# Retimed attention/expert schedule: three-bank score ring, single output bank, junk scratch folded into xT, later expert products

A Trainium2 kernel in raw Bass, reviewed for correctness before it was run.

## The reference

~~~python
import numpy as np
import jax
import jax.numpy as jnp
def _softmax(x, axis=-1):
    return jax.nn.softmax(x, axis=axis)
def _gelu(x):
    return jax.nn.gelu(x, approximate=True)
def _silu(x):
    return jax.nn.silu(x)
def _sigmoid(x):
    return jax.nn.sigmoid(x)
def _layernorm(x, axis=-1, eps=1e-05):
    m = jnp.mean(x, axis=axis, keepdims=True)
    v = jnp.var(x, axis=axis, keepdims=True)
    return (x - m) / jnp.sqrt(v + eps)
def _scatter_add(tgt, idx, src, axis=0):
    return tgt.at[idx].add(src)
def _segment_sum(src, seg, n):
    return jax.ops.segment_sum(src, seg, n)
kernel_name = 'mk_prb_d1_jaxref_r8_3ff0d7'
def setup_inputs(seed: int=0):
    np.random.seed(seed)
    _w = jnp.asarray
    def _L0_attn_setup():
        import jax, jax.numpy as jnp
        import numpy as np
        D_MODEL = 128
        N_HEADS = 16
        N_GROUPS = 4
        D_HEAD = D_MODEL // N_HEADS
        HPG = N_HEADS // N_GROUPS
        B, T = (2, 256)
        def _rope(x):
            t, d = (x.shape[2], x.shape[3])
            pos = jnp.arange(t, dtype=jnp.float32)[:, None]
            freq = jnp.exp(-(jnp.arange(0, d, 2, dtype=jnp.float32) / d) * jnp.log(jnp.float32(10000.0)))
            angle = pos * freq
            cos, sin = (jnp.cos(angle), jnp.sin(angle))
            xe, xo = (x[..., ::2], x[..., 1::2])
            re = xe * cos - xo * sin
            ro = xe * sin + xo * cos
            return jnp.stack([re, ro], axis=-1).reshape(x.shape)
        key = jax.random.key(seed)
        ks = jax.random.split(key, 10)
        s = 0.02
        return {'x': jax.random.normal(ks[0], (B, T, D_MODEL), dtype=jnp.float32), 'Wq': jax.random.normal(ks[1], (D_MODEL, D_MODEL), dtype=jnp.float32) * s, 'bq': jax.random.normal(ks[2], (D_MODEL,), dtype=jnp.float32) * s, 'Wk': jax.random.normal(ks[3], (D_MODEL, N_GROUPS * D_HEAD), dtype=jnp.float32) * s, 'bk': jax.random.normal(ks[4], (N_GROUPS * D_HEAD,), dtype=jnp.float32) * s, 'Wv': jax.random.normal(ks[5], (D_MODEL, N_GROUPS * D_HEAD), dtype=jnp.float32) * s, 'bv': jax.random.normal(ks[6], (N_GROUPS * D_HEAD,), dtype=jnp.float32) * s, 'Wo': jax.random.normal(ks[7], (D_MODEL, D_MODEL), dtype=jnp.float32) * s, 'bo': jax.random.normal(ks[8], (D_MODEL,), dtype=jnp.float32) * s}
    _L0_attn_in = _L0_attn_setup()
    def _L0_ffn_setup():
        import jax, jax.numpy as jnp
        import numpy as np
        B, S, H, DFF, E, K = (2, 256, 128, 256, 8, 2)
        def _moe(x, Wg, W1, b1, W2, b2, W3, b3):
            Bm, Sm, Hm = x.shape
            xt = x.reshape(-1, Hm)
            gout = xt @ Wg.T
            topv, topi = jax.lax.top_k(gout, K)
            w = jax.nn.softmax(topv, axis=-1)
            comb = jnp.einsum('tke,tk->te', jax.nn.one_hot(topi, E, dtype=x.dtype), w)
            g = jnp.einsum('th,efh->etf', xt, W1) + b1[:, None, :]
            v = jnp.einsum('th,efh->etf', xt, W2) + b2[:, None, :]
            h = jax.nn.silu(g) * v
            eo = jnp.einsum('etf,ehf->eth', h, W3) + b3[:, None, :]
            out = jnp.einsum('eth,te->th', eo, comb)
            return out.reshape(Bm, Sm, Hm)
        key = jax.random.key(seed)
        ks = jax.random.split(key, 8)
        sc_h = 1.0 / np.sqrt(H)
        sc_f = 1.0 / np.sqrt(DFF)
        x = jax.random.normal(ks[0], (B, S, H), dtype=jnp.float32)
        Wg = jax.random.uniform(ks[1], (E, H), jnp.float32, -sc_h, sc_h)
        W1 = jax.random.uniform(ks[2], (E, DFF, H), jnp.float32, -sc_h, sc_h)
        b1 = jax.random.uniform(ks[3], (E, DFF), jnp.float32, -sc_h, sc_h)
        W2 = jax.random.uniform(ks[4], (E, DFF, H), jnp.float32, -sc_h, sc_h)
        b2 = jax.random.uniform(ks[5], (E, DFF), jnp.float32, -sc_h, sc_h)
        W3 = jax.random.uniform(ks[6], (E, H, DFF), jnp.float32, -sc_f, sc_f)
        b3 = jax.random.uniform(ks[7], (E, H), jnp.float32, -sc_f, sc_f)
        return {'x': x, 'Wg': Wg, 'W1': W1, 'b1': b1, 'W2': W2, 'b2': b2, 'W3': W3, 'b3': b3}
    _L0_ffn_in = _L0_ffn_setup()
    _d = {'L0_attn_x': _L0_attn_in['x'], 'L0_attn_Wq': _L0_attn_in['Wq'], 'L0_attn_bq': _L0_attn_in['bq'], 'L0_attn_Wk': _L0_attn_in['Wk'], 'L0_attn_bk': _L0_attn_in['bk'], 'L0_attn_Wv': _L0_attn_in['Wv'], 'L0_attn_bv': _L0_attn_in['bv'], 'L0_attn_Wo': _L0_attn_in['Wo'], 'L0_attn_bo': _L0_attn_in['bo'], 'L0_ffn_Wg': _L0_ffn_in['Wg'], 'L0_ffn_W1': _L0_ffn_in['W1'], 'L0_ffn_b1': _L0_ffn_in['b1'], 'L0_ffn_W2': _L0_ffn_in['W2'], 'L0_ffn_b2': _L0_ffn_in['b2'], 'L0_ffn_W3': _L0_ffn_in['W3'], 'L0_ffn_b3': _L0_ffn_in['b3']}
    _x0 = _d['L0_attn_x']
    _d['L0_attn_x'] = jax.random.normal(jax.random.fold_in(jax.random.key(seed), 1), (2, 1024, 128), dtype=_x0.dtype)
    del _x0
    return _d
def reference(L0_attn_x, L0_attn_Wq, L0_attn_bq, L0_attn_Wk, L0_attn_bk, L0_attn_Wv, L0_attn_bv, L0_attn_Wo, L0_attn_bo, L0_ffn_Wg, L0_ffn_W1, L0_ffn_b1, L0_ffn_W2, L0_ffn_b2, L0_ffn_W3, L0_ffn_b3):
    def _L0_attn_ref(x, Wq, bq, Wk, bk, Wv, bv, Wo, bo):
        import jax, jax.numpy as jnp
        import numpy as np
        D_MODEL = 128
        N_HEADS = 16
        N_GROUPS = 4
        D_HEAD = D_MODEL // N_HEADS
        HPG = N_HEADS // N_GROUPS
        B, T = (2, 256)
        def _rope(x):
            t, d = (x.shape[2], x.shape[3])
            pos = jnp.arange(t, dtype=jnp.float32)[:, None]
            freq = jnp.exp(-(jnp.arange(0, d, 2, dtype=jnp.float32) / d) * jnp.log(jnp.float32(10000.0)))
            angle = pos * freq
            cos, sin = (jnp.cos(angle), jnp.sin(angle))
            xe, xo = (x[..., ::2], x[..., 1::2])
            re = xe * cos - xo * sin
            ro = xe * sin + xo * cos
            return jnp.stack([re, ro], axis=-1).reshape(x.shape)
        b, t, _ = x.shape
        q = (x @ Wq + bq).reshape(b, t, N_HEADS, D_HEAD).transpose(0, 2, 1, 3)
        k = (x @ Wk + bk).reshape(b, t, N_GROUPS, D_HEAD).transpose(0, 2, 1, 3)
        v = (x @ Wv + bv).reshape(b, t, N_GROUPS, D_HEAD).transpose(0, 2, 1, 3)
        k = jnp.repeat(k, HPG, axis=1)
        v = jnp.repeat(v, HPG, axis=1)
        q = _rope(q)
        k = _rope(k)
        scale = jnp.float32(np.sqrt(D_HEAD))
        scores = jnp.einsum('bhtd,bhsd->bhts', q, k) / scale
        causal = jnp.tril(jnp.ones((t, t), dtype=bool))
        scores = jnp.where(causal, scores, -jnp.inf)
        probs = jax.nn.softmax(scores, axis=-1)
        attn = jnp.einsum('bhts,bhsd->bhtd', probs, v)
        out = attn.transpose(0, 2, 1, 3).reshape(b, t, N_HEADS * D_HEAD)
        return out @ Wo + bo
    def _L0_ffn_ref(x, Wg, W1, b1, W2, b2, W3, b3):
        import jax, jax.numpy as jnp
        import numpy as np
        B, S, H, DFF, E, K = (2, 256, 128, 256, 8, 2)
        def _moe(x, Wg, W1, b1, W2, b2, W3, b3):
            Bm, Sm, Hm = x.shape
            xt = x.reshape(-1, Hm)
            gout = xt @ Wg.T
            topv, topi = jax.lax.top_k(gout, K)
            w = jax.nn.softmax(topv, axis=-1)
            comb = jnp.einsum('tke,tk->te', jax.nn.one_hot(topi, E, dtype=x.dtype), w)
            g = jnp.einsum('th,efh->etf', xt, W1) + b1[:, None, :]
            v = jnp.einsum('th,efh->etf', xt, W2) + b2[:, None, :]
            h = jax.nn.silu(g) * v
            eo = jnp.einsum('etf,ehf->eth', h, W3) + b3[:, None, :]
            out = jnp.einsum('eth,te->th', eo, comb)
            return out.reshape(Bm, Sm, Hm)
        return _moe(x, Wg, W1, b1, W2, b2, W3, b3)
    x = L0_attn_x
    xn = _layernorm(x, axis=-1)
    x = x + _L0_attn_ref(xn, L0_attn_Wq, L0_attn_bq, L0_attn_Wk, L0_attn_bk, L0_attn_Wv, L0_attn_bv, L0_attn_Wo, L0_attn_bo) + _L0_ffn_ref(xn, L0_ffn_Wg, L0_ffn_W1, L0_ffn_b1, L0_ffn_W2, L0_ffn_b2, L0_ffn_W3, L0_ffn_b3)
    return x
_drawn_inputs = setup_inputs
def setup_inputs(seed=0):
    import zlib
    import numpy as np
    out = dict(_drawn_inputs(seed))
    spreads = {}
    factors = {'L0_attn_Wq': 8.0,
     'L0_attn_bq': 8.0,
     'L0_attn_Wk': 8.0,
     'L0_attn_bk': 8.0,
     'L0_attn_Wv': 8.0,
     'L0_attn_bv': 8.0,
     'L0_attn_Wo': 8.0,
     'L0_attn_bo': 2.709,
     'L0_ffn_b1': 8.0,
     'L0_ffn_b2': 8.0,
     'L0_ffn_b3': 4.187}
    for name, (base, spread) in spreads.items():
        noise = np.random.default_rng([zlib.crc32(name.encode()), seed]).standard_normal(out[name].shape)
        drawn = base * np.exp(spread * noise) if base else spread * noise
        out[name] = jnp.asarray(drawn.astype(out[name].dtype))
    for name, factor in factors.items():
        out[name] = (out[name] * factor).astype(out[name].dtype)
    return out
~~~

## The kernel before

This version passed the check below.

Parts that the change does not touch are left out, as marked.

~~~python
from contextlib import ExitStack
import concourse.bass as bass
from concourse import mybir
ALU = mybir.AluOpType
ACT = mybir.ActivationFunctionType
F32 = mybir.dt.float32
F32R = mybir.dt.float32r
BF16 = mybir.dt.bfloat16
AX_X = mybir.AxisListType.X
P = 128
B, T, D = 2, 1024, 128
HEADS, GROUPS, DH = 16, 4, 8
HPG = HEADS // GROUPS
E, DFF = 8, 256
TB = T // P
NTB = B * TB
NG = B * GROUPS
EPS = 1e-5
MASKED = -1e30
PARTS = 3
M_ROW = PARTS * PARTS * DH
PACK = {}
# ... lines 23 to 27 left out
PACK_N = _at
CONST = {}
# ... lines 30 to 34 left out
CONST_N = _at
CONST_FIRST = CONST["cosq"][0]
UNITS = 36
STEPS = 10
STEP_PARTS = [
# ... lines 40 to 50 left out
P_UNITS = []
STEP_LAST_UNIT = []
STEP_OF_UNIT = []
# ... lines 54 to 70 left out
HAS_DIAGONAL = [any(t0 == j * P for j, t0, n in parts) for parts in STEP_PARTS]
MASKS = sum(HAS_DIAGONAL)
S_UNITS = []
for _h in range(HPG):
    for _i in (3, 4, 5, 6, 7):
        S_UNITS.append([(_h, _i, 0, 512, 0)])
    S_UNITS.append([(_h, 7, 512, 512, 0)])
    S_UNITS.append([(_h, 0, 0, 128, 0), (_h, 2, 0, 384, 128)])
    S_UNITS.append([(_h, 4, 512, 128, 0), (_h, 6, 512, 384, 128)])
    S_UNITS.append([(_h, 1, 0, 256, 0), (_h, 5, 512, 256, 256)])
assert len(S_UNITS) == UNITS
RING_PER_GROUP = UNITS + 3
CHUNKS = 8
CHUNK = B * T // CHUNKS
POSITIONS = 40
PV_AT = {6: 0, 10: 1, 12: 2, 16: 3, 20: 4, 24: 5, 28: 6, 32: 7, 36: 8, 38: 9}
EVAC_AT = {14: 0, 38: 1}
OT_AT = {17: 0, 39: 1}
M_AT = 33
MOE_ITEMS = []
for _c in range(CHUNKS):
    MOE_ITEMS += [(_c, "up0"), (_c, "up1")] + ([(_c - 1, "down")] if _c else [])
MOE_ITEMS.append((CHUNKS - 1, "down"))
MOE_INDEX = {_item: _i for _i, _item in enumerate(MOE_ITEMS)}
def _spread(first, last, n):
    at = {}
    span = last - first + 1
    for i in range(n):
        at.setdefault(first + i * span // n, []).append(i)
    return at
S_AT = _spread(5, 31, UNITS)
MOE_AT = {}
for _i, _item in enumerate(MOE_ITEMS):
    MOE_AT.setdefault(_i * (POSITIONS - 3) // (len(MOE_ITEMS) - 1), []).append(_item)
SPLIT_AT = {3: 0, 9: 1, 15: 2, 21: 3}
QUARTER = 2 * DFF // 4
def up_count(c, f):
    return 2 * c + f + 1
TAIL_AT = {0: [("comb", 0, 0)], 2: [("comb", 0, 1)], 4: [("comb", 0, 2)], 6: [("comb", 0, 3)], 8: [("turn", 0, 0)],
           10: [("turn", 0, 1)], 12: [("project", 0, 0)], 14: [("project", 0, 1)], 20: [("turn", 1, 0)],
           23: [("project", 1, 0)]}
TAIL_END = [("turn", 1, 1), ("project", 1, 1)]
TAIL_INDEX = {}
_i = 0
for _p in range(POSITIONS):
    for _w in TAIL_AT.get(_p, []) + ([("outputs", 1, OT_AT[_p])] if _p in OT_AT else []):
        TAIL_INDEX[_w] = _i
        _i += 1
# ... lines 119 to 121 left out
def attention_and_experts(nc, x, pack, const, wa, wd, zrow, out):
    q_dram = nc.dram_tensor("q_parts", (NG, PARTS, DH, HPG * T), BF16).ap()
    k_dram = nc.dram_tensor("k_parts", (NG, PARTS, DH, T), BF16).ap()
    with ExitStack() as ctx:
        def sb(name, shape, dt=F32):
            return ctx.enter_context(nc.sbuf_tensor(name, shape, dt))
        def sem(name):
            return ctx.enter_context(nc.semaphore(name))
        pk = sb("pk", [P, PACK_N])
        cn = sb("cn", [P, CONST_N])
        xs = sb("xs", [P, NTB, D])
        acc = sb("acc", [P, NTB, D])
        stats = sb("stats", [P, NTB, 6])
        meanvar = sb("meanvar", [P, NTB, 2])
        rstd = sb("rstd", [P, NTB])
        deviation = sb("deviation", [P, NTB])
        xT = sb("xT", [P, B * T])
        xh = sb("xh", [P, B * T], F32R)
        xl = sb("xl", [P, B * T], F32R)
        q_part = sb("q_part", [P, PARTS, T], BF16)
        krope_a = sb("krope_a", [P, 512])
        krope_b = sb("krope_b", [P, 512])
        k_part = sb("k_part", [P, PARTS, 512], BF16)
        qs = sb("qs", [P, 2, HPG * T], BF16)
        ks = sb("ks", [P, 2, T], BF16)
        vt = sb("vt", [P, NG, TB, 32])
        vcur = sb("vcur", [P, 2, TB, 32])
        pt = sb("pt", [P, 4, HPG * 512])
        rope_a, rope_b = pt[:, 3, 0:T], pt[:, 3, T:2 * T]
        junk = sb("junk", [P, 4, 512])
        mx = sb("mx", [P, HPG, TB])
        mx_a = sb("mx_a", [P, HPG, 4])
        mx_b = sb("mx_b", [P, HPG, 4])
        mrow = sb("mrow", [HPG * TB, PARTS, P], BF16)
        mres = sb("mres", [HPG * TB, 2, P])
        o_t = sb("o_t", [P, 2, 512])
        rl = sb("rl", [P, 2, 16])
        on = sb("on", [P, TB, NG // 2, 2 * HPG * DH])
        xn = sb("xn", [P, NTB, D])
        on_t = xn[:, :, :].rearrange("p (b i) c -> p b i c", b=B)
# ... lines 162 to 166 left out
        comb_t = sb("comb_t", [E, B * T])
        w_raw = sb("w_raw", [P, 2, 2 * DFF + 4])
        w_h = sb("w_h", [P, 2, 2 * DFF], F32R)
        w_l = sb("w_l", [P, 2, 2 * DFF], F32R)
        w_down = sb("w_down", [P, 2, 2 * D])
        half_b1 = sb("half_b1", [P, 2, 2])
        th = sb("th", [P, 2, 2, CHUNK])
        zz = sb("zz", [P, 2, CHUNK])
        h_part = sb("h_part", [P, 2, CHUNK])
        hh = sb("hh", [P, 2, 2, CHUNK])
        bank = [ctx.enter_context(nc.psum_tensor(f"bank{i}", [P, 512], F32)) for i in range(8)]
        p_bank = bank[0:2]
        r_bank = bank[2:4]
        o_bank = bank[4:6]
        m_bank = bank[6:8]
        def pkc(name, rows=P):
            a, b = PACK[name]
            return pk[0:rows, a:b]
        def cnc(name):
            a, b = CONST[name]
            return cn[:, a:b]
        ident = cnc("ident")
        x_loaded = [sem(f"x_loaded{b}") for b in range(B)]
        pack_loaded = sem("pack_loaded")
# ... lines 191 to 223 left out
        pv_step = sem("pv_step")
        o_copied = sem("o_copied")
        r_full = sem("r_full")
        r_free = sem("r_free")
        mx_done = sem("mx_done")
        mrow_done = sem("mrow_done")
        up_made = sem("up_made")
        act_made = sem("act_made")
        factor_made = sem("factor_made")
        h_begun = sem("h_begun")
        h_made = sem("h_made")
        down_made = sem("down_made")
        acc_added = sem("acc_added")
        stored = sem("stored")
        P_CREDIT, R_CREDIT, PT_CREDIT, O_CREDIT, ACC_CREDIT = 2, 2, 4, 2, 2
        waited = sem("waited")
        STACK_DMAS = PARTS * PARTS + PARTS + 1
        block = ctx.enter_context(nc.Block())
        def wait_apart(eng, semaphore, value):
            eng.wait_ge(semaphore, value)
            eng.sem_inc(waited, 1)
        @block.sync
        def _(sp):
            def load_stack(m, par):
# ... lines 248 to 266 left out
            def group(n, half, experts):
                sp.wait_ge(exp_done, n * UNITS + P_CREDIT)
                load_stack(n + 1, 1 - half)
                sp.wait_ge(pv_step, n * STEPS + PT_CREDIT)
                load_v(n + 1, 1 - half)
                if experts:
                    sp.wait_ge(acc_added, n * CHUNKS + CHUNKS + ACC_CREDIT)
                    load_expert(n + 2, half)
                load_maxima(n + 1, 1 - half)
# ... lines 276 to 308 left out
            for b in range(B):
                for i in range(2):
                    sp.wait_ge(r_free, NG * RING_PER_GROUP + TAIL_INDEX["project", b, i] + 1 + R_CREDIT)
                    sp.dma_start(out[b, 512 * i:512 * (i + 1)].rearrange("(i p) c -> p i c", p=P),
                                 acc[:, TB * b + 4 * i:TB * b + 4 * i + 4, :]).then_inc(stored, 16)
            sp.wait_ge(stored, 16 * B * 2)
        @block.gpsimd
        def _(pool):
            def split_expert(m, par, turn):
                wait_apart(pool, w_loaded[par], 32 * (turn + 1))
                pool.tensor_copy(w_h[:, par, :], w_raw[:, par, 0:2 * DFF]).then_inc(w_split, 1)
                pool.tensor_scalar(half_b1[:, par, :], w_raw[:, par, 2 * DFF:2 * DFF + 2], 0.5, None, ALU.mult)\
                    .then_inc(w_split, 1)
# ... lines 322 to 324 left out
                pool.tensor_tensor(w_l[:, par, :], w_raw[:, par, 0:2 * DFF], w_h[:, par, :].bitcast(F32),
                                   ALU.subtract).then_inc(w_split, 1)
            def mask(n, half, s):
                wait_apart(pool, exp_done, n * UNITS + STEP_LAST_UNIT[s] + 1 + P_CREDIT)
                width = sum(w for _, _, w in STEP_PARTS[s])
                c = 0
                for _, _, w in STEP_PARTS[s]:
                    v = pt[:, (half * STEPS + s) % 4, 0:HPG * width].rearrange("p (h c) -> p h c", h=HPG)[:, :, c:c + P]
                    ins = pool.affine_select(out=v, in_=v, compare_op=ALU.is_ge, fill=0.0, base=0,
                                             pattern=[[0, HPG], [1, P]], channel_multiplier=-1)
                    c += w
                ins.then_inc(mask_done, 1)
            def expert_h(m, c, f):
                h = hh[:, c % 2, f, :]
                pool.wait_ge(factor_made, m * 2 * CHUNKS + up_count(c, f))
                pool.tensor_tensor(h_part[:, f, :], th[:, c % 2, f, :], h, ALU.mult).then_inc(h_begun, 1)
                pool.wait_ge(h_begun, m * 2 * CHUNKS + up_count(c, f))
                pool.tensor_tensor(h, h_part[:, f, :], h, ALU.add).then_inc(h_made, 1)
            def group(n, half, front, k=None):
                for pos in range(POSITIONS):
                    for s in range(STEPS):
                        if STEP_LAST_UNIT[s] == pos and HAS_DIAGONAL[s]:
                            mask(n, half, s)
                    if front:
                        for c, kind in MOE_AT.get(pos, []):
                            if kind != "down":
                                expert_h(n + 1, c, int(kind[2]))
                    if k is not None and pos == 12:
                        split_expert(n + 2, half, k + 1)
            pool.memset(qs[:, :, :].bitcast(F32), 0.0).then_inc(cleared, 1)
            pool.memset(ks[:, :, :].bitcast(F32), 0.0).then_inc(cleared, 1)
            pool.memset(vt[:, :, :, :], 0.0).then_inc(cleared, 1)
            pool.wait_ge(cleared, 3)
            pool.memset(vt[:, :, :, DH:DH + 1], 1.0).then_inc(cleared, 1)
            for b in range(B):
                pool.wait_ge(x_loaded[b], 16)
            pool.wait_ge(pack_loaded, 16)
            pool.tensor_tensor(acc[:, :, :], xs[:, :, :], pkc("bo").unsqueeze(1).to_broadcast([P, NTB, D]), ALU.add)\
                .then_inc(acc_begun, 1)
            for i in range(4):
                pool.wait_ge(xh_done, i + 1)
                pool.tensor_tensor(xl[:, 512 * i:512 * (i + 1)], xT[:, 512 * i:512 * (i + 1)],
                                   xh[:, 512 * i:512 * (i + 1)].bitcast(F32), ALU.subtract).then_inc(xl_done, 1)
            pool.wait_ge(comb_done, 1)
# ... lines 369 to 379 left out
        def _(act):
            def exp_unit(n, half, u):
                s = STEP_OF_UNIT[u]
                first = STEP_LAST_UNIT[s - 1] + 1 if s else 0
                if u == first:
                    act.wait_ge(pv_step, n * STEPS + s + 1)
                act.wait_ge(p_full, n * UNITS + u + 1)
                at = (u - first) * 512
                nc.scalar.activation(pt[:, (half * STEPS + s) % 4, at:at + 512], p_bank[u % 2][:, :], ACT.Exp)\
                    .then_inc(exp_done, 1)
            def expert_act(m, par, c, f):
                act.wait_ge(up_made, m * 2 * CHUNKS + 2 * c + f + 1)
                src = m_bank[MOE_INDEX[c, f"up{f}"] % 2][:, 0:CHUNK]
                nc.scalar.activation(th[:, c % 2, f, :], src, ACT.Tanh, bias=half_b1[:, par, f:f + 1], scale=0.5)
                nc.scalar.activation(zz[:, f, :], src, ACT.Identity, bias=half_b1[:, par, f:f + 1], scale=0.5)\
                    .then_inc(act_made, 1)
            def copy_outputs(n, x):
                act.wait_ge(pv_step, n * STEPS + (3, STEPS)[x] + PT_CREDIT)
                nc.scalar.copy(o_t[:, x, :], o_bank[x][:, :]).then_inc(o_copied, 1)
            def group(n, half, front):
                for pos in range(POSITIONS):
                    if pos < UNITS:
                        exp_unit(n, half, pos)
                    if front:
                        for c, kind in MOE_AT.get(pos, []):
                            if kind != "down":
                                expert_act(n + 1, 1 - half, c, int(kind[2]))
                    if pos in EVAC_AT:
                        copy_outputs(n, EVAC_AT[pos])
            act.dma_start(cn[:, 0:CONST_FIRST], const[:, 0:CONST_FIRST]).then_inc(const_loaded, 16)
            act.dma_start(cn[:, CONST_FIRST:CONST_N], const[:, CONST_FIRST:CONST_N]).then_inc(tables_loaded, 16)
            act.sem_inc(exp_done, P_CREDIT)
            act.sem_inc(o_copied, O_CREDIT)
            for b in range(B):
                act.wait_ge(var_due, b + 1)
                nc.scalar.activation(deviation[:, TB * b:TB * (b + 1)], rstd[:, TB * b:TB * (b + 1)], ACT.Sqrt)\
                    .then_inc(deviation_done, 1)
            for i in range(4):
                act.wait_ge(xT_made, i + 1)
                nc.scalar.copy(xT[:, 512 * i:512 * (i + 1)], bank[i][:, :]).then_inc(xT_done, 1)
            for i in range(3):
                for a in range(PARTS):
                    act.wait_ge(part_due, 3 * i + a + 1)
                    src, dst = (krope_a, k_part[:, a, :]) if i == 0 else (rope_a, q_part[:, a, :])
                    if i == 2 and a == 0:
                        act.wait_ge(q_stored[0], 16 * GROUPS * PARTS)
                    nc.scalar.copy(dst, src[:, :]).then_inc(part_done, 1)
                if i == 1:
                    act.wait_ge(gate_due, 1)
# ... lines 429 to 432 left out
            with act.Fori(0, NG // 2 - 1) as k:
                for half in range(2):
                    group(2 * k + half, half, True)
            group(NG - 2, 0, True)
            group(NG - 1, 1, False)
        @block.vector
        def _(dve):
            steps = [0]
            def link(ins):
                ins.then_inc(own, 1)
                steps[0] += 1
                dve.wait_ge(own, steps[0])
            ring = {}
            def score_unit(m, u, r):
                wait_apart(dve, r_full, m_ring(m) + r + 1)
                b = ring_bank(m, r)
                pieces = S_UNITS[u]
                for n, (h, i, s0, w, c) in enumerate(pieces):
                    src = r_bank[b][:, c:c + w]
                    if i < 4:
                        dst = mx[:, h, i:i + 1]
                    else:
                        dst = (mx_b if s0 else mx_a)[:, h, i - 4:i - 3]
                    if s0 + w == (i + 1) * P:
                        ins = dve.tensor_tensor_reduce(junk[:, 2 * b + n, 0:w], src, cnc("mask")[:, 512 - w:512],
                                                       1.0, MASKED, ALU.add, ALU.max, dst)
                    else:
                        ins = dve.tensor_reduce(dst, src, AX_X, ALU.max)
                ins.then_inc(r_free, 1)
            def m_ring(m):
                return m * RING_PER_GROUP
            half_of = [0]
            def ring_bank(m, r):
                return (half_of[0] * RING_PER_GROUP + r) % 2
            def group_maxima(m):
                dve.wait_ge(r_free, m_ring(m) + ring["last_score"] + 1 + R_CREDIT)
                dve.tensor_tensor(mx[:, :, 4:8], mx_a[:, :, :], mx_b[:, :, :], ALU.max).then_inc(mx_done, 1)
            def maxima_rows(m, r, taken=1):
                dve.wait_ge(r_full, m_ring(m) + r + 1)
                src = r_bank[ring_bank(m, r)][0:HPG * TB, 0:P]
                base = 3 * m
                dve.tensor_copy(mrow[:, 0, :], src).then_inc(mstep, 1)
                dve.wait_ge(mstep, base + 1)
                dve.tensor_tensor(mres[:, 0, :], src, mrow[:, 0, :], ALU.subtract).then_inc(r_free, taken)
                dve.wait_ge(r_free, m_ring(m) + r + taken + R_CREDIT)
                dve.tensor_copy(mrow[:, 1, :], mres[:, 0, :]).then_inc(mstep, 1)
                dve.wait_ge(mstep, base + 2)
                dve.tensor_tensor(mres[:, 1, :], mres[:, 0, :], mrow[:, 1, :], ALU.subtract).then_inc(mstep, 1)
                dve.wait_ge(mstep, base + 3)
                dve.tensor_copy(mrow[:, 2, :], mres[:, 1, :]).then_inc(mrow_done, 1)
            mstep = sem("mstep")
            rlstep = sem("rlstep")
            def outputs(m, r, n, k, half, x):
                dve.wait_ge(r_full, m_ring(m) + r + 1)
                src = r_bank[ring_bank(m, r)][:, :].rearrange("p (i h c) -> p i h c", i=4, h=HPG)
                flat = r_bank[ring_bank(m, r)][:, :].rearrange("p (q c) -> p q c", c=32)
                dve.reciprocal(rl[:, x, :], flat[:, :, DH]).then_inc(rlstep, 1)
                dve.wait_ge(rlstep, 2 * n + x + 1)
                dst = on[:, 4 * x:4 * x + 4, bass.ds(k, 1), 32 * half:32 * half + 32]
                dst = dst.rearrange("p i o (h d) -> p (i o) h d", h=HPG)
                inv = rl[:, x, :].rearrange("p (i h) -> p i h", i=4).unsqueeze(3).to_broadcast([P, 4, HPG, DH])
                dve.tensor_tensor(dst, src[:, :, :, 0:DH], inv, ALU.mult).then_inc(r_free, 1)
            def expert_factor(m, par, c, f):
                dve.wait_ge(act_made, m * 2 * CHUNKS + up_count(c, f))
                dve.scalar_tensor_tensor(out=hh[:, c % 2, f, :],
                                         in0=m_bank[MOE_INDEX[c, f"up{f}"] % 2][:, CHUNK:2 * CHUNK],
                                         scalar=w_raw[:, par, 2 * DFF + 2 + f:2 * DFF + 3 + f], in1=zz[:, f, :],
                                         op0=ALU.add, op1=ALU.mult).then_inc(factor_made, 1)
            def expert_add(m, par, c):
                dve.wait_ge(down_made, m * CHUNKS + c + 1)
                for i in range(2):
                    t = 2 * c + i
                    ins = dve.scalar_tensor_tensor(out=acc[:, t, :], in0=m_bank[MOE_INDEX[c, "down"] % 2][:, D * i:D * (i + 1)],
                                                   scalar=comb_cur[:, par, t:t + 1], in1=acc[:, t, :],
                                                   op0=ALU.mult, op1=ALU.add)
                ins.then_inc(acc_added, 1)
            def moe(m, par, items):
                for c, kind in items:
                    if kind == "down":
                        expert_add(m, par, c)
                    else:
                        expert_factor(m, par, c, int(kind[2]))
            def due(pos):
                return ([w for w in MOE_AT.get(pos - 2, []) if w[1] != "down"]
                        + [w for w in MOE_AT.get(pos - 1, []) if w[1] == "down"])
            def group(n, k, half, front):
                m = n + 1
                half_of[0] = 1 - half if front else 0
                r = 0
                for pos in range(POSITIONS):
                    if front:
                        moe(m, 1 - half, due(pos))
                    if front:
                        for u in S_AT.get(pos, []):
                            score_unit(m, u, r)
                            ring["last_score"] = r
                            r += 1
# ... lines 530 to 542 left out
            for b in range(B):
# ... lines 544 to 554 left out
                for i in range(lo, hi):
                    ins = dve.tensor_scalar(xn[:, i, :], xs[:, i, :], meanvar[:, i, 0:1], rstd[:, i:i + 1],
                                            ALU.subtract, ALU.mult)
                ins.then_inc(xn_done, 1)
            dve.wait_ge(pack_loaded, 16)
            dve.wait_ge(const_loaded, 16)
# ... lines 561 to 575 left out
            def q_of(b):
                if b:
                    dve.wait_ge(part_done, 6)
                for c in range(2):
                    ins = rope(rope_a[:, 512 * c:512 * (c + 1)], rope_b[:, 512 * c:512 * (c + 1)], q_made,
                               2 * b + c + 1, bank[4 + c], bank[6 + c], "bq", "bqr",
                               cnc("cosq")[:, 512 * c:512 * (c + 1)], cnc("sinq")[:, 512 * c:512 * (c + 1)])
                    ins.then_inc(q_taken, 1)
                dve.wait_ge(q_taken, 2 * b + 2)
                parts(1 + b, rope_a, rope_b, q_part)
            q_of(0)
            for b in range(B):
# ... lines 588 to 591 left out
                for g in range(GROUPS):
                    ins = dve.tensor_tensor(vt[:, GROUPS * b + g, :, 0:DH], src[:, :, DH * g:DH * (g + 1)],
                                            pkc("bv")[:, DH * g:DH * (g + 1)].unsqueeze(1).to_broadcast([P, TB, DH]),
                                            ALU.add)
                dve.tensor_copy(gate[:, TB * b:TB * (b + 1), :], src[:, :, 32:40]).then_inc(v_made, 1)
            dve.wait_ge(v_made, 2)
            def col(i):
# ... lines 599 to 617 left out
            dve.tensor_tensor(gtmp[:, 0], gtmp[:, 1], col(0), ALU.mult)
            link(dve.tensor_tensor(gtmp[:, 4], gtmp[:, 2], col(1), ALU.mult))
            dve.tensor_tensor(comb[:, :, :].rearrange("p e i -> p i e"), gtmp[:, 0], gtmp[:, 4], ALU.add)\
                .then_inc(comb_done, 1)
            for i in range(4):
                dve.wait_ge(xT_done, i + 1)
                dve.tensor_copy(xh[:, 512 * i:512 * (i + 1)], xT[:, 512 * i:512 * (i + 1)]).then_inc(xh_done, 1)
            q_of(1)
            dve.wait_ge(acc_begun, 1)
            half_of[0] = 0
            r = 0
            moe_at = _spread(0, UNITS - 1, len(MOE_ITEMS))
            for u in range(UNITS):
                score_unit(0, u, r)
                ring["last_score"] = r
                r += 1
                if u >= 2:
                    moe(0, 0, [MOE_ITEMS[i] for i in moe_at.get(u - 2, [])])
            group_maxima(0)
            for u in (UNITS - 2, UNITS - 1):
                moe(0, 0, [MOE_ITEMS[i] for i in moe_at.get(u, [])])
            maxima_rows(0, r, RING_PER_GROUP - UNITS)
            with dve.Fori(0, NG // 2 - 1) as k:
                for half in range(2):
                    group(2 * k + half, k, half, True)
            group(NG - 2, NG // 2 - 1, 0, True)
            def tail(r, what):
                kind, b, i = what
                dve.wait_ge(r_full, m_ring(NG) + r + 1)
                src = r_bank[ring_bank(NG, r)]
                if kind == "comb":
                    ins = dve.tensor_copy(comb_t[:, 512 * i:512 * (i + 1)], src[0:E, :])
                elif kind == "turn":
                    ins = dve.tensor_copy(on_t[:, b, 4 * i:4 * i + 4, :].rearrange("p i c -> p (i c)"), src[:, :])
                else:
                    dst = acc[:, TB * b + 4 * i:TB * b + 4 * i + 4, :].rearrange("p i c -> p (i c)")
                    ins = dve.tensor_tensor(dst, dst, src[:, :], ALU.add)
                ins.then_inc(r_free, 1)
            m = NG
            half_of[0] = 0
            r = 0
            for pos in range(POSITIONS):
                for what in TAIL_AT.get(pos, []):
                    tail(r, what)
                    r += 1
                if pos in OT_AT:
                    outputs(m, r, NG - 1, NG // 2 - 1, 1, OT_AT[pos])
                    r += 1
            for what in TAIL_END:
                tail(r, what)
                r += 1
        @block.tensor
        def _(pe):
            half_of = [0]
            def ring_fill(m, r):
                pe.wait_ge(r_free, m * RING_PER_GROUP + r + 1)
                return r_bank[(half_of[0] * RING_PER_GROUP + r) % 2]
            def score_unit(m, par, u, r):
                if u == 0:
                    pe.wait_ge(stack_loaded, 16 * STACK_DMAS * (m + 1))
                dst = ring_fill(m, r)
                for h, i, s0, w, c in S_UNITS[u]:
                    q0 = h * T + i * P
                    mm = pe.matmul(dst[:, c:c + w], qs[:, par, q0:q0 + P], ks[:, par, s0:s0 + w], start=True,
                                   stop=True)
                mm.then_inc(r_full, 1)
            def turn_maxima(m, r, made=1):
                dst = ring_fill(m, r)
                pe.wait_ge(mx_done, m + 1)
                pe.transpose(dst[0:HPG * TB, 0:P], mx[:, :, :].rearrange("p h i -> p (h i)"), ident)\
                    .then_inc(r_full, made)
            def prob_unit(n, par, u):
                if u == 0:
                    pe.wait_ge(m_loaded, 16 * PARTS * (n + 1))
                pe.wait_ge(exp_done, n * UNITS + u + 1)
                for h, j, t0, w, c in P_UNITS[u]:
                    mm = pe.matmul(p_bank[u % 2][:, c:c + w], ks[:, par, j * P:(j + 1) * P],
                                   qs[:, par, h * T + t0:h * T + t0 + w], start=True, stop=True)
                mm.then_inc(p_full, 1)
            def pv(n, par, s):
                x = 0 if s < 3 else 1
                if s == 0:
                    pe.wait_ge(v_loaded, 16 * (n + 1))
                if s in (0, 3):
                    pe.wait_ge(o_copied, 2 * n + x + 1)
                pe.wait_ge(exp_done, n * UNITS + STEP_LAST_UNIT[s] + 1 + P_CREDIT)
                if HAS_DIAGONAL[s]:
                    pe.wait_ge(mask_done, n * MASKS + sum(HAS_DIAGONAL[:s + 1]))
                parts = STEP_PARTS[s]
                width = sum(w for _, _, w in parts)
                c = 0
                for j, t0, w in parts:
                    for h in range(HPG):
                        at = h * width + c
                        mm = pe.matmul(o_bank[x][32 * h:32 * (h + 1), t0 - 512 * x:t0 - 512 * x + w],
                                       vcur[:, par, j, :], pt[:, (par * STEPS + s) % 4, at:at + w],
                                       start=(s in (0, 3)), stop=(s in (2, STEPS - 1)), skip_group_check=True)
                    c += w
                mm.then_inc(pv_step, 1)
            def turn_outputs(m, r, n, x):
                dst = ring_fill(m, r)
                pe.wait_ge(o_copied, 2 * n + x + 1 + O_CREDIT)
                for i in range(4):
                    mm = pe.transpose(dst[:, P * i:P * (i + 1)], o_t[:, x, P * i:P * (i + 1)], ident)
                mm.then_inc(r_full, 1)
            def free_bank(m, c, kind):
                i = MOE_INDEX[c, kind]
                if i >= 2:
                    before, what = MOE_ITEMS[i - 2]
                    if what == "down":
                        pe.wait_ge(acc_added, m * CHUNKS + before + 1 + ACC_CREDIT)
                    else:
                        pe.wait_ge(factor_made, m * 2 * CHUNKS + up_count(before, int(what[2])))
                else:
                    pe.wait_ge(acc_added, m * CHUNKS + i - 1 + ACC_CREDIT)
                return m_bank[i % 2]
            def moe(m, par, items):
                for c, kind in items:
                    if kind != "down":
# ... lines 737 to 741 left out
                        for i in range(2):
                            w = slice(DFF * i + P * f, DFF * i + P * (f + 1))
                            for a, (wt, xt) in enumerate(((w_h, xh), (w_h, xl), (w_l, xh))):
                                mm = pe.matmul(dst[:, CHUNK * i:CHUNK * (i + 1)], wt[:, par, w], xt[:, tok],
                                               start=(a == 0), stop=(a == 2))
                        mm.then_inc(up_made, 1)
                    else:
                        pe.wait_ge(h_made, m * 2 * CHUNKS + up_count(c, 1))
                        dst = free_bank(m, c, kind)
                        for i in range(2):
                            for f in range(2):
                                mm = pe.matmul(dst[:, D * i:D * (i + 1)], hh[:, c % 2, f, P * i:P * (i + 1)],
                                               w_down[:, par, D * f:D * (f + 1)], start=(f == 0), stop=(f == 1))
                        mm.then_inc(down_made, 1)
            def group(n, half, front):
                m = n + 1
                half_of[0] = 1 - half if front else 0
                r = 0
                for pos in range(POSITIONS):
                    if pos < UNITS:
                        prob_unit(n, half, pos)
                    if front:
                        for u in S_AT.get(pos, []):
                            score_unit(m, 1 - half, u, r)
                            r += 1
                        if pos == M_AT:
                            turn_maxima(m, r)
                            r += 1
                        moe(m, 1 - half, MOE_AT.get(pos, []))
                    else:
                        for what in TAIL_AT.get(pos, []):
                            tail(r, what)
                            r += 1
# ... lines 775 to 783 left out
            def tail(r, what):
                kind, b, i = what
                dst = ring_fill(NG, r)
                def taken(*w):
                    pe.wait_ge(r_free, NG * RING_PER_GROUP + TAIL_INDEX[w] + 1 + R_CREDIT)
                if kind == "turn" and b == 1:
                    taken("outputs", 1, i)
                if kind == "project":
                    taken("turn", b, i)
                for j in range(4):
# ... lines 794 to 798 left out
                    else:
                        t = TB * b + 4 * i + j
                        pe.matmul(part, on_t[:, b, 4 * i + j, :], pkc("Wo"), start=True, stop=False)
                        mm = pe.matmul(part, comb_t[:, P * t:P * (t + 1)], pkc("b3", E), start=False, stop=True)
                mm.then_inc(r_full, 1)
            pe.sem_inc(pv_step, PT_CREDIT)
            pe.wait_ge(const_loaded, 16)
            for i in range(4):
                pe.wait_ge(xn_done, i // 2 + 1)
                for j in range(4):
                    mm = pe.transpose(bank[i][:, P * j:P * (j + 1)], xn[:, 4 * i + j, :], ident)
                mm.then_inc(xT_made, 1)
            pe.wait_ge(pack_loaded, 16)
            def q_of(b):
                for c in range(2):
# ... lines 814 to 818 left out
                    pe.matmul(bank[4 + c][:, :], pkc("Wq"), tok, start=True, stop=True)
                    pe.matmul(bank[6 + c][:, :], pkc("Wqr"), tok, start=True, stop=True).then_inc(q_made, 1)
            q_of(0)
            pe.wait_ge(xT_done, 4)
            for i, w in ((0, "Wk"), (1, "Wkr")):
                for c in range(4):
                    mm = pe.matmul(bank[i][32 * c:32 * (c + 1), :], pkc(w), xT[:, 512 * c:512 * (c + 1)], start=True,
                                   stop=True)
            mm.then_inc(k_made, 1)
            for b in range(B):
                for j in range(TB):
                    t = TB * b + j
                    mm = pe.matmul(bank[2 + b][:, 40 * j:40 * (j + 1)], xT[:, P * t:P * (t + 1)], pkc("Wvg"),
                                   start=True, stop=True)
                mm.then_inc(vg_made, 1)
            q_of(1)
            pe.wait_ge(v_made, 2)
# ... lines 836 to 849 left out
def _tables():
# ... lines 851 to 856 left out
    sin = np.repeat(np.sin(angle), 2, axis=1).T * np.tile(np.array([-1, 1], np.float32), DH // 2)[:, None]
    scale = np.float32(1) / np.sqrt(np.float32(DH))
    c[:, slice(*CONST["cosq"])] = np.tile(cos, (HEADS, 1)) * scale
    c[:, slice(*CONST["sinq"])] = np.tile(sin, (HEADS, 1)) * scale
    for name, t in (("cosk", cos), ("sink", sin)):
        halves = [np.tile(t[:, 512 * (i % 2):512 * (i % 2) + 512], (GROUPS, 1)) for i in range(4)]
# ... lines 863 to 869 left out
def kernel(**inputs):
# ... lines 871 to 878 left out
    wide = {"Wq": a["Wq"], "Wqr": a["Wq"][:, swap], "Wk": a["Wk"], "Wkr": a["Wk"][:, swap[:32]],
            "Wvg": np.concatenate([a["Wv"], a["Wg"].T], axis=1), "bq": a["bq"][:, None], "bqr": a["bq"][swap][:, None],
            "bk": np.tile(a["bk"], 4)[:, None], "bkr": np.tile(a["bk"][swap[:32]], 4)[:, None],
            "bv": np.tile(a["bv"][None], (P, 1)), "Wo": a["Wo"], "bo": np.tile(a["bo"][None], (P, 1))}
# ... lines 883 to 894 left out
    args = [nc.dram_tensor(n, v.shape, _mybir.dt.from_np(v.dtype), kind="ExternalInput").ap()
            for n, v in arrays.items()]
    args.append(nc.dram_tensor("out_x", (B, T, D), F32, kind="ExternalOutput").ap())
# ... lines 898 to 900 left out
~~~

## The change

The change tightens the per-group software pipeline. Probability units are packed into 34 positions, score units start at position 1, and the value matmuls, evacuations and output turns move earlier to match. The score/turn ring grows from two PSUM banks to three so that the tensor engine can run further ahead of the vector engine. The bank for this comes from attention outputs, which now share one bank because their two halves are never accumulated at once. The write-only scratch of the masked maxima moves into `xT`, which is dead by then, and the Pool products run two positions later, when their factors are ready.

~~~diff
--- before.py
+++ after.py
@@ -82,11 +82,11 @@
 RING_PER_GROUP = UNITS + 3
 CHUNKS = 8
 CHUNK = B * T // CHUNKS
 POSITIONS = 40
-PV_AT = {6: 0, 10: 1, 12: 2, 16: 3, 20: 4, 24: 5, 28: 6, 32: 7, 36: 8, 38: 9}
-EVAC_AT = {14: 0, 38: 1}
-OT_AT = {17: 0, 39: 1}
+PV_AT = {5: 0, 9: 1, 11: 2, 15: 3, 19: 4, 22: 5, 26: 6, 30: 7, 33: 8, 35: 9}
+EVAC_AT = {12: 0, 36: 1}
+OT_AT = {14: 0, 38: 1}
 M_AT = 33
 MOE_ITEMS = []
 for _c in range(CHUNKS):
     MOE_ITEMS += [(_c, "up0"), (_c, "up1")] + ([(_c - 1, "down")] if _c else [])
@@ -97,14 +97,14 @@
     span = last - first + 1
     for i in range(n):
         at.setdefault(first + i * span // n, []).append(i)
     return at
-S_AT = _spread(5, 31, UNITS)
+S_AT = _spread(1, 31, UNITS)
+P_AT = _spread(0, 33, UNITS)
 MOE_AT = {}
 for _i, _item in enumerate(MOE_ITEMS):
     MOE_AT.setdefault(_i * (POSITIONS - 3) // (len(MOE_ITEMS) - 1), []).append(_item)
-SPLIT_AT = {3: 0, 9: 1, 15: 2, 21: 3}
-QUARTER = 2 * DFF // 4
+H_LATER = 2
 def up_count(c, f):
     return 2 * c + f + 1
 TAIL_AT = {0: [("comb", 0, 0)], 2: [("comb", 0, 1)], 4: [("comb", 0, 2)], 6: [("comb", 0, 3)], 8: [("turn", 0, 0)],
            10: [("turn", 0, 1)], 12: [("project", 0, 0)], 14: [("project", 0, 1)], 20: [("turn", 1, 0)],
@@ -135,8 +135,9 @@
         meanvar = sb("meanvar", [P, NTB, 2])
         rstd = sb("rstd", [P, NTB])
         deviation = sb("deviation", [P, NTB])
         xT = sb("xT", [P, B * T])
+        junk = xT[:, :].rearrange("p (n c) -> p n c", c=512)
         xh = sb("xh", [P, B * T], F32R)
         xl = sb("xl", [P, B * T], F32R)
         q_part = sb("q_part", [P, PARTS, T], BF16)
         krope_a = sb("krope_a", [P, 512])
@@ -147,9 +148,8 @@
         vt = sb("vt", [P, NG, TB, 32])
         vcur = sb("vcur", [P, 2, TB, 32])
         pt = sb("pt", [P, 4, HPG * 512])
         rope_a, rope_b = pt[:, 3, 0:T], pt[:, 3, T:2 * T]
-        junk = sb("junk", [P, 4, 512])
         mx = sb("mx", [P, HPG, TB])
         mx_a = sb("mx_a", [P, HPG, 4])
         mx_b = sb("mx_b", [P, HPG, 4])
         mrow = sb("mrow", [HPG * TB, PARTS, P], BF16)
@@ -175,10 +175,10 @@
         h_part = sb("h_part", [P, 2, CHUNK])
         hh = sb("hh", [P, 2, 2, CHUNK])
         bank = [ctx.enter_context(nc.psum_tensor(f"bank{i}", [P, 512], F32)) for i in range(8)]
         p_bank = bank[0:2]
-        r_bank = bank[2:4]
-        o_bank = bank[4:6]
+        r_bank = bank[2:5]
+        o_bank = bank[5]
         m_bank = bank[6:8]
         def pkc(name, rows=P):
             a, b = PACK[name]
             return pk[0:rows, a:b]
@@ -234,9 +234,9 @@
         h_made = sem("h_made")
         down_made = sem("down_made")
         acc_added = sem("acc_added")
         stored = sem("stored")
-        P_CREDIT, R_CREDIT, PT_CREDIT, O_CREDIT, ACC_CREDIT = 2, 2, 4, 2, 2
+        P_CREDIT, R_CREDIT, PT_CREDIT, O_CREDIT, ACC_CREDIT = 2, 3, 4, 1, 2
         waited = sem("waited")
         STACK_DMAS = PARTS * PARTS + PARTS + 1
         block = ctx.enter_context(nc.Block())
         def wait_apart(eng, semaphore, value):
@@ -342,16 +342,19 @@
                 pool.tensor_tensor(h, h_part[:, f, :], h, ALU.add).then_inc(h_made, 1)
             def group(n, half, front, k=None):
                 for pos in range(POSITIONS):
                     for s in range(STEPS):
-                        if STEP_LAST_UNIT[s] == pos and HAS_DIAGONAL[s]:
+                        if STEP_LAST_UNIT[s] in P_AT.get(pos, []) and HAS_DIAGONAL[s]:
                             mask(n, half, s)
                     if front:
-                        for c, kind in MOE_AT.get(pos, []):
+                        for c, kind in MOE_AT.get(pos - H_LATER, []):
                             if kind != "down":
                                 expert_h(n + 1, c, int(kind[2]))
                     if k is not None and pos == 12:
                         split_expert(n + 2, half, k + 1)
+                if front:
+                    for pos in range(POSITIONS - H_LATER, POSITIONS):
+                        assert all(kind == "down" for c, kind in MOE_AT.get(pos, []))
             pool.memset(qs[:, :, :].bitcast(F32), 0.0).then_inc(cleared, 1)
             pool.memset(ks[:, :, :].bitcast(F32), 0.0).then_inc(cleared, 1)
             pool.memset(vt[:, :, :, :], 0.0).then_inc(cleared, 1)
             pool.wait_ge(cleared, 3)
@@ -394,13 +397,13 @@
                 nc.scalar.activation(zz[:, f, :], src, ACT.Identity, bias=half_b1[:, par, f:f + 1], scale=0.5)\
                     .then_inc(act_made, 1)
             def copy_outputs(n, x):
                 act.wait_ge(pv_step, n * STEPS + (3, STEPS)[x] + PT_CREDIT)
-                nc.scalar.copy(o_t[:, x, :], o_bank[x][:, :]).then_inc(o_copied, 1)
+                nc.scalar.copy(o_t[:, x, :], o_bank[:, :]).then_inc(o_copied, 1)
             def group(n, half, front):
                 for pos in range(POSITIONS):
-                    if pos < UNITS:
-                        exp_unit(n, half, pos)
+                    for u in P_AT.get(pos, []):
+                        exp_unit(n, half, u)
                     if front:
                         for c, kind in MOE_AT.get(pos, []):
                             if kind != "down":
                                 expert_act(n + 1, 1 - half, c, int(kind[2]))
@@ -444,33 +447,30 @@
                 dve.wait_ge(own, steps[0])
             ring = {}
             def score_unit(m, u, r):
                 wait_apart(dve, r_full, m_ring(m) + r + 1)
-                b = ring_bank(m, r)
+                b = r_bank[r % len(r_bank)]
                 pieces = S_UNITS[u]
                 for n, (h, i, s0, w, c) in enumerate(pieces):
-                    src = r_bank[b][:, c:c + w]
+                    src = b[:, c:c + w]
                     if i < 4:
                         dst = mx[:, h, i:i + 1]
                     else:
                         dst = (mx_b if s0 else mx_a)[:, h, i - 4:i - 3]
                     if s0 + w == (i + 1) * P:
-                        ins = dve.tensor_tensor_reduce(junk[:, 2 * b + n, 0:w], src, cnc("mask")[:, 512 - w:512],
+                        ins = dve.tensor_tensor_reduce(junk[:, 2 * (r % 2) + n, 0:w], src, cnc("mask")[:, 512 - w:512],
                                                        1.0, MASKED, ALU.add, ALU.max, dst)
                     else:
                         ins = dve.tensor_reduce(dst, src, AX_X, ALU.max)
                 ins.then_inc(r_free, 1)
             def m_ring(m):
                 return m * RING_PER_GROUP
-            half_of = [0]
-            def ring_bank(m, r):
-                return (half_of[0] * RING_PER_GROUP + r) % 2
             def group_maxima(m):
                 dve.wait_ge(r_free, m_ring(m) + ring["last_score"] + 1 + R_CREDIT)
                 dve.tensor_tensor(mx[:, :, 4:8], mx_a[:, :, :], mx_b[:, :, :], ALU.max).then_inc(mx_done, 1)
             def maxima_rows(m, r, taken=1):
                 dve.wait_ge(r_full, m_ring(m) + r + 1)
-                src = r_bank[ring_bank(m, r)][0:HPG * TB, 0:P]
+                src = r_bank[r % len(r_bank)][0:HPG * TB, 0:P]
                 base = 3 * m
                 dve.tensor_copy(mrow[:, 0, :], src).then_inc(mstep, 1)
                 dve.wait_ge(mstep, base + 1)
                 dve.tensor_tensor(mres[:, 0, :], src, mrow[:, 0, :], ALU.subtract).then_inc(r_free, taken)
@@ -483,10 +483,10 @@
             mstep = sem("mstep")
             rlstep = sem("rlstep")
             def outputs(m, r, n, k, half, x):
                 dve.wait_ge(r_full, m_ring(m) + r + 1)
-                src = r_bank[ring_bank(m, r)][:, :].rearrange("p (i h c) -> p i h c", i=4, h=HPG)
-                flat = r_bank[ring_bank(m, r)][:, :].rearrange("p (q c) -> p q c", c=32)
+                src = r_bank[r % len(r_bank)][:, :].rearrange("p (i h c) -> p i h c", i=4, h=HPG)
+                flat = r_bank[r % len(r_bank)][:, :].rearrange("p (q c) -> p q c", c=32)
                 dve.reciprocal(rl[:, x, :], flat[:, :, DH]).then_inc(rlstep, 1)
                 dve.wait_ge(rlstep, 2 * n + x + 1)
                 dst = on[:, 4 * x:4 * x + 4, bass.ds(k, 1), 32 * half:32 * half + 32]
                 dst = dst.rearrange("p i o (h d) -> p (i o) h d", h=HPG)
@@ -516,9 +516,8 @@
                 return ([w for w in MOE_AT.get(pos - 2, []) if w[1] != "down"]
                         + [w for w in MOE_AT.get(pos - 1, []) if w[1] == "down"])
             def group(n, k, half, front):
                 m = n + 1
-                half_of[0] = 1 - half if front else 0
                 r = 0
                 for pos in range(POSITIONS):
                     if front:
                         moe(m, 1 - half, due(pos))
@@ -623,9 +622,8 @@
                 dve.wait_ge(xT_done, i + 1)
                 dve.tensor_copy(xh[:, 512 * i:512 * (i + 1)], xT[:, 512 * i:512 * (i + 1)]).then_inc(xh_done, 1)
             q_of(1)
             dve.wait_ge(acc_begun, 1)
-            half_of[0] = 0
             r = 0
             moe_at = _spread(0, UNITS - 1, len(MOE_ITEMS))
             for u in range(UNITS):
                 score_unit(0, u, r)
@@ -643,9 +641,9 @@
             group(NG - 2, NG // 2 - 1, 0, True)
             def tail(r, what):
                 kind, b, i = what
                 dve.wait_ge(r_full, m_ring(NG) + r + 1)
-                src = r_bank[ring_bank(NG, r)]
+                src = r_bank[r % len(r_bank)]
                 if kind == "comb":
                     ins = dve.tensor_copy(comb_t[:, 512 * i:512 * (i + 1)], src[0:E, :])
                 elif kind == "turn":
                     ins = dve.tensor_copy(on_t[:, b, 4 * i:4 * i + 4, :].rearrange("p i c -> p (i c)"), src[:, :])
@@ -653,9 +651,8 @@
                     dst = acc[:, TB * b + 4 * i:TB * b + 4 * i + 4, :].rearrange("p i c -> p (i c)")
                     ins = dve.tensor_tensor(dst, dst, src[:, :], ALU.add)
                 ins.then_inc(r_free, 1)
             m = NG
-            half_of[0] = 0
             r = 0
             for pos in range(POSITIONS):
                 for what in TAIL_AT.get(pos, []):
                     tail(r, what)
@@ -667,12 +664,11 @@
                 tail(r, what)
                 r += 1
         @block.tensor
         def _(pe):
-            half_of = [0]
             def ring_fill(m, r):
                 pe.wait_ge(r_free, m * RING_PER_GROUP + r + 1)
-                return r_bank[(half_of[0] * RING_PER_GROUP + r) % 2]
+                return r_bank[r % len(r_bank)]
             def score_unit(m, par, u, r):
                 if u == 0:
                     pe.wait_ge(stack_loaded, 16 * STACK_DMAS * (m + 1))
                 dst = ring_fill(m, r)
@@ -708,9 +704,9 @@
                 c = 0
                 for j, t0, w in parts:
                     for h in range(HPG):
                         at = h * width + c
-                        mm = pe.matmul(o_bank[x][32 * h:32 * (h + 1), t0 - 512 * x:t0 - 512 * x + w],
+                        mm = pe.matmul(o_bank[32 * h:32 * (h + 1), t0 - 512 * x:t0 - 512 * x + w],
                                        vcur[:, par, j, :], pt[:, (par * STEPS + s) % 4, at:at + w],
                                        start=(s in (0, 3)), stop=(s in (2, STEPS - 1)), skip_group_check=True)
                     c += w
                 mm.then_inc(pv_step, 1)
@@ -754,13 +750,12 @@
                                                w_down[:, par, D * f:D * (f + 1)], start=(f == 0), stop=(f == 1))
                         mm.then_inc(down_made, 1)
             def group(n, half, front):
                 m = n + 1
-                half_of[0] = 1 - half if front else 0
                 r = 0
                 for pos in range(POSITIONS):
-                    if pos < UNITS:
-                        prob_unit(n, half, pos)
+                    for u in P_AT.get(pos, []):
+                        prob_unit(n, half, u)
                     if front:
                         for u in S_AT.get(pos, []):
                             score_unit(m, 1 - half, u, r)
                             r += 1
~~~

## The check

The check is the build for the chip, then a run in the instruction-level simulator with its race detector on. The run must end, and the outputs must be finite and agree with the reference within bounds. The ways it can end:

A. it passes
B. a data race: two accesses to the same memory (SBUF, PSUM or DRAM) that nothing orders, a PSUM bank conflict among them
C. a semaphore race: a wait that different increments can meet, or an increment or clear that is not ordered with a wait and can change what the wait sees
D. deadlock or hang: instructions wait on each other for ever, whether the build finds the cycle, the simulator stops, or the run times out
E. NaN or inf turns up in an output or on the way
F. wrong values: finite, but they differ from the reference by more than the check allows
G. a read of memory that was never written or still holds another tile's data, or an access out of bounds
H. the build refuses the kernel: no space, an operand or instruction that the hardware rules do not allow, or a check of the builder such as low-precision accumulation
I. the chip stops the program with an error

## The review, before the run

**Ring of three banks.** `ring_fill` waits for `r_free >= m*39 + r + 1`, and `R_CREDIT` is 3. So slot r is filled once r-3 has been consumed, which is the last user of `r_bank[r % 3]`. A group makes 36 + 1 + 2 = 39 entries and 39 % 3 = 0, so dropping `half_of` is right. The prologue's last entry, r = 36, counts three times, and group 1's r = 0 needs 40, so it waits for that entry. Safe.

**bank[4] joining the ring.** `q_of(1)` uses banks 4 to 7. Ring slot 2 is now filled with no ring wait. Expert item 0 goes to `bank[6]` right after score unit 0, and it already needs the q banks drained. That covers bank 4 before r = 2, although the wait itself lies in lines not shown.

**Single o_bank, O_CREDIT 1.** `pv` at s = 3 waits for 2n+2, so the x = 0 copy of this group is done. At s = 0 it waits for 2n+1, so the x = 1 copy of the previous group is done. `turn_outputs` waits for 2n+x+2. Correct.

**Schedule.** `P_AT` puts step-ending units 3,7,9,13,17,21,25,29,33,35 at positions 2,6,8,12,16,19,23,27,31,33. `PV_AT` follows each by two or three positions. Step s needs `pv` s-4, always earlier. The evacuation at 12 follows pv 2 at 11, and the turn at 14 precedes pv 3 at 15. Scores at position 1 need a stack load whose own wait is only for the previous group's exponentials. `TAIL_INDEX` is derived from `OT_AT`. No cycle found.

**Expert products.** Pool runs at MOE position + 2, matching `due`. Each `down` comes at least two positions after its last product on Pool. Reuse of `th` and `hh` is ordered by `h_made`, because down(c) precedes up(c+2) on PE.

**junk inside xT.** PE's reads of `xT` precede `q_made`, which DVE waits on. Pool's read for `xl` must precede DVE's first score unit. That holds only if PE waits for `xl_done` before score 0, and those lines are not shown.

**junk slot reuse: least trust.** Before, the slot was `2 * b + n` with two banks. DVE's unit r+2 waited for `r_full`, which PE gave only after unit r had incremented `r_free`. The semaphore chain therefore ordered both writes to one slot. Now the slot is `2 * (r % 2) + n`, still reused at distance two, while the ring orders only distance three.

Numbers from the prologue:
- Unit 7 has pieces (0,4,512,128) and (0,6,512,384). Both are diagonal and write `junk[:, 2, 0:128]` and `junk[:, 3, 0:384]`.
- Unit 9 is (1,3,0,512), diagonal, and writes `junk[:, 2, 0:512]`.
- PE's fill of r = 9 waits for `r_free >= 10`, which is 7 consumed, units 0 to 6.
- `moe_at` places items at 6, 7, 9, 10. The last expert wait on PE before unit 9 is item 5 at u = 7, on `factor_made` of item 3, which DVE issues after score 6.
- DVE's own wait in between is `down_made` for chunk 0, which PE issued at u = 6.

Nothing proves unit 7's write landed before unit 9's begins. Units 5/7 and 6/8 escape only through expert waits.

The question is whether same-engine write-after-write counts. The Trainium skill's VectorE page says back-to-back DVE instructions are not a visibility fence for read-after-write. This kernel behaves as if overwrites count too. It puts `pool.wait_ge(cleared, 3)` between two Pool memsets of `vt`, gives `h_part` a slot per f, and gave `junk` a slot per bank and piece.

**Numerics and shapes.** `junk` is never read. The `xT` view is exactly 4 x 512, and SBUF use shrinks. `SPLIT_AT` and `QUARTER` look unused.

Chances: A 29, B 60, C 2, D 4, E 1, F 1, G 1, H 2, I 0.

Forecast: B.

## The result

The version failed with a data race.

~~~text
RaceCondition: Single-core race (core 0)
WRITE(xT) without proper synchronization with prior op WRITE(xT) which is DVE instruction #120, but this WRITE is only synchronized with DVE instructions through #119.
Prior Instruction I-1868 : DVE TENSOR_TENSOR_REDUCE_ADD_MAX out=[dt.float32@xT_set+1024:[[2048, 128], [1, 128]], dt.float32@mx_b_set:[[16, 128], [1, 1]]] in=[dt.float32@bank3_set:[[512, 128], [1, 128]], dt.float32@cn_set+3592:[[3720, 128], [1, 128]], -1000000000000000000000000000000, 1] isa_opcode=174 verify=True op_name=TENSOR_TENSOR_REDUCE_ADD_MAX rd1_en=True subdim=0 shape=CustomDveShape.TTSS imm2=0.0 row=1 perf_max=0 stateful=False 
Current Instruction I-1879 : DVE TENSOR_TENSOR_REDUCE_ADD_MAX out=[dt.float32@xT_set+1024:[[2048, 128], [1, 512]], dt.float32@mx_set+11:[[32, 128], [1, 1]]] in=[dt.float32@bank2_set:[[512, 128], [1, 512]], dt.float32@cn_set+3208:[[3720, 128], [1, 512]], -1000000000000000000000000000000, 1] isa_opcode=174 verify=True op_name=TENSOR_TENSOR_REDUCE_ADD_MAX rd1_en=True subdim=0 shape=CustomDveShape.TTSS imm2=0.0 row=1 perf_max=0 stateful=False 
~~~

## The repair

A later version passed the same check. Against the failing version:

~~~diff
--- before.py
+++ after.py
@@ -443,27 +443,26 @@
             steps = [0]
             def link(ins):
                 ins.then_inc(own, 1)
                 steps[0] += 1
                 dve.wait_ge(own, steps[0])
             ring = {}
             def score_unit(m, u, r):
                 wait_apart(dve, r_full, m_ring(m) + r + 1)
                 b = r_bank[r % len(r_bank)]
-                pieces = S_UNITS[u]
-                for n, (h, i, s0, w, c) in enumerate(pieces):
+                for h, i, s0, w, c in S_UNITS[u]:
                     src = b[:, c:c + w]
                     if i < 4:
                         dst = mx[:, h, i:i + 1]
                     else:
                         dst = (mx_b if s0 else mx_a)[:, h, i - 4:i - 3]
                     if s0 + w == (i + 1) * P:
-                        ins = dve.tensor_tensor_reduce(junk[:, 2 * (r % 2) + n, 0:w], src, cnc("mask")[:, 512 - w:512],
+                        ins = dve.tensor_tensor_reduce(junk[:, r % len(r_bank), c:c + w], src, cnc("mask")[:, 512 - w:512],
                                                        1.0, MASKED, ALU.add, ALU.max, dst)
                     else:
                         ins = dve.tensor_reduce(dst, src, AX_X, ALU.max)
                 ins.then_inc(r_free, 1)
             def m_ring(m):
                 return m * RING_PER_GROUP
             def group_maxima(m):
                 dve.wait_ge(r_free, m_ring(m) + ring["last_score"] + 1 + R_CREDIT)
                 dve.tensor_tensor(mx[:, :, 4:8], mx_a[:, :, :], mx_b[:, :, :], ALU.max).then_inc(mx_done, 1)
~~~

## Which parts matter

Each of these was run through the same check:

- only the part of the repair at lines 460 to 460 (from `ins = dve.tensor_tensor_reduce(junk[:, 2 * (r % 2) + n, 0:w], src, cnc`) of the failing version: passed the check

## Why

**The fault.** The change deepens the score ring from two banks to three (`r_bank = bank[2:5]`, `R_CREDIT` 3). The scratch slot of the masked maximum still alternates over two:

`ins = dve.tensor_tensor_reduce(junk[:, 2 * (r % 2) + n, 0:w], src, ...`

Piece n of unit r therefore writes the same slot as piece n of unit r-2. The vector engine starts unit r after `wait_apart(dve, r_full, m_ring(m) + r + 1)`. The tensor engine raises `r_full` after `pe.wait_ge(r_free, m * RING_PER_GROUP + r + 1)`. With three credits, that wait shows only units up to r-3 consumed.

**The message decoded.**
- The prior write's `mx_b_set` at offset 0 is h = 0, i = 4, the first piece of unit 7. Its source `bank3` is `r_bank[7 % 3]`, and slot 2 * (7 % 2) is `xT` offset 1024.
- The current write's `mx_set+11` is 1 * 8 + 3, so h = 1, i = 3, which is unit 9. Its source `bank2` is `r_bank[9 % 3]`, and slot 2 * (9 % 2) is again offset 1024.
- The fill of unit 9 needs `r_free` at 10, which is seven units consumed, 0 to 6.

**Which pass.** Operands do not show it, but the spacing of the instruction numbers does. Counting each wait and `sem_inc` as one instruction, the prologue runs as follows: 1868 and 1869 are unit 7; 1870 to 1873 are unit 8's wait, `sem_inc` and two pieces; 1874 to 1876 are `expert_add` of chunk 0; 1877 to 1879 are unit 9's wait, `sem_inc` and write. In `group`, that `expert_add` falls before unit 7, and unit 9 would be 1876 if the lines left out of `group` add nothing between them. So the report fits the prologue.

There the instruction just before unit 7 is the `expert_factor` of item 3. The tensor engine waits for it in `free_bank` of item 5, which agrees with "through #119", provided the prologue lines not shown place item 5 before unit 9 and the tool's # numbers leave out waits and `sem_inc`s.

Earlier diagonal pairs two units apart escape if those lines also place item 4 before unit 7 and item 5 before unit 8. Unit 7 after unit 5 is covered by item 4's wait on item 2's factor, and unit 8 after unit 6 by item 5's wait.

Before the change the slot was `2 * b + n`, with b the index of one of two banks and two credits. Slot and bank were reused together, so the bank's semaphore chain also ordered the scratch.

**The repair.** The index becomes `junk[:, r % len(r_bank), c:c + w]`. The slot now equals the bank index. The last writer of unit 9's slot is unit 6, which the fill of unit 9 has waited for. Across groups it holds because 39 % 3 = 0.

The column range `c:c + w` keeps the two pieces of a unit apart, for example 0 to 128 and 128 to 512, now that n no longer selects a slot. Changing the slot index alone and keeping `0:w` would make the pieces of one unit overlap (not run).

The run of line 460 alone passed, so that line is the whole repair. Dropping `pieces` and `enumerate` is tidying. The line cures the race, because the reuse distance now equals the distance the semaphores prove.

**Not at fault.** The shared `o_bank`, `P_AT`, `PV_AT`, `H_LATER` and the placing of `junk` inside `xT` all stay in the version that passes.

**Not settled.** The message names one pair. Which other pairs also lacked an order, in the prologue or in the loop, no run shows.

## On a chip

Probably only the checker objects: both writes land in `junk`, whose contents no shown line reads (the shown reads of `xT` want its earlier contents), and the repaired version keeps `junk` in `xT` and still agrees with the reference, so the order of the two writes reaches no output. This rests on the code and that run. The Trainium skill's VectorE page reports stale data for a same-engine read after write without a semaphore, but says nothing of two unread writes, and no chip run is shown.

## The review in hindsight

The review forecast B and named the line, the pair and the reason. The deciding step was to set two distances side by side: "still reused at distance two, while the ring orders only distance three". It then worked this out to units 7 and 9 at `junk[:, 2, ...]`, the pair the tool reported. It also saw that the expert waits cover units 5/7 and 6/8, and that the last such wait before unit 9 is on item 3's factor. That agrees with the tool's #119.

Its 29 for A came from the open question "whether same-engine write-after-write counts". Part of the support it gave is weak. The `pool.wait_ge(cleared, 3)` between memsets is on the Pool engine and does not show what the checker asks of the vector engine. The stronger sign was the old slot `2 * b + n`, which it also cited: unread scratch had been tied to the bank whose semaphores order it.

## What to carry to other kernels

When a ring grows deeper, find every buffer indexed by the ring counter, scratch outputs included, and compare its reuse distance with the distance the credits now prove. Here, with a modulus of 2 under three credits, the ring no longer ordered a unit after the one two before it. The simulator's race detector objects to two unordered writes by the vector engine to the same bytes even when no shown line reads what they wrote. Here the repair indexed the scratch by the ring's own slot, so that the ring's semaphores order its reuse, and by the piece's own columns, so that the pieces of one unit do not overlap.
